# A change to a kernel

A Trainium2 kernel in raw Bass for eight cores. Each change is traced through the code before it is run; then its result is given, and at the end why.

## The inputs

From the reference program:

~~~python
kernel_name = 'mk_prb_d1_jaxref_2048_f175f1'
def setup_inputs(seed: int = 0):
    np.random.seed(seed)
    _w = jnp.asarray
    def _L0_attn_setup():
        import jax, jax.numpy as jnp
        import numpy as np
        D_MODEL = 2048
        D_INNER = 4096
        LN_EPS = 1e-05
        key = jax.random.key(seed)
        k1, k2, k3, k4 = jax.random.split(key, 4)
        B, S = (2, 4096)
        x = jax.random.normal(k1, (B, S, D_MODEL), dtype=jnp.float32)
        gamma = jnp.ones((D_MODEL,), dtype=jnp.float32)
        beta = jnp.zeros((D_MODEL,), dtype=jnp.float32)
        W_in = jax.random.normal(k2, (2 * D_INNER, D_MODEL), dtype=jnp.float32) * 0.02
        W_out = jax.random.normal(k3, (D_MODEL, D_INNER), dtype=jnp.float32) * 0.02
        dt_min, dt_max = (0.001, 0.1)
        dt = jax.random.uniform(k4, (D_INNER,), dtype=jnp.float32) * (dt_max - dt_min) + dt_min
        return {'x': x, 'gamma': gamma, 'beta': beta, 'W_in': W_in, 'W_out': W_out, 'dt': dt}
    _L0_attn_in = _L0_attn_setup()
    def _L0_ffn_setup():
        import jax, jax.numpy as jnp
        import numpy as np
        ZERO_POINT = 128.0
        def _dequant(wq, scale):
            return (wq.astype(jnp.float32) - ZERO_POINT) * scale[:, None]
        key = jax.random.key(seed)
        ks = jax.random.split(key, 7)
        H, I = (2048, 8192)
        B, S = (2, 2048)
        hidden_state = jax.random.normal(ks[0], (B, S, H), dtype=jnp.float32)
        gate_w = jax.random.randint(ks[1], (I, H), 0, 256, dtype=jnp.int32)
        up_w = jax.random.randint(ks[2], (I, H), 0, 256, dtype=jnp.int32)
        down_w = jax.random.randint(ks[3], (H, I), 0, 256, dtype=jnp.int32)
        gate_scale = jax.random.uniform(ks[4], (I,), dtype=jnp.float32) * 0.02
        up_scale = jax.random.uniform(ks[5], (I,), dtype=jnp.float32) * 0.02
        down_scale = jax.random.uniform(ks[6], (H,), dtype=jnp.float32) * 0.02
        return {'hidden_state': hidden_state, 'gate_w': gate_w, 'gate_scale': gate_scale, 'up_w': up_w, 'up_scale': up_scale, 'down_w': down_w, 'down_scale': down_scale}
    _L0_ffn_in = _L0_ffn_setup()
    _d = {
        "L0_attn_x": _L0_attn_in["x"],
        "L0_attn_gamma": _L0_attn_in["gamma"],
        "L0_attn_beta": _L0_attn_in["beta"],
        "L0_attn_W_in": _L0_attn_in["W_in"],
        "L0_attn_W_out": _L0_attn_in["W_out"],
        "L0_attn_dt": _L0_attn_in["dt"],
        "L0_ffn_gate_w": _L0_ffn_in["gate_w"],
        "L0_ffn_gate_scale": _L0_ffn_in["gate_scale"],
        "L0_ffn_up_w": _L0_ffn_in["up_w"],
        "L0_ffn_up_scale": _L0_ffn_in["up_scale"],
        "L0_ffn_down_w": _L0_ffn_in["down_w"],
        "L0_ffn_down_scale": _L0_ffn_in["down_scale"],
    }
    _x0 = _d["L0_attn_x"]
    _d["L0_attn_x"] = jax.random.normal(jax.random.fold_in(jax.random.key(seed), 1), (16, 2048, 2048), dtype=_x0.dtype)
    del _x0
    return _d
~~~

## The kernel

This version passes the check below. Parts that the changes do not touch are left out, as marked.

~~~python
import numpy as np
from contextlib import ExitStack
import concourse.bass as bass
import concourse.mybir as mybir
import concourse.bass_utils as _bu
from concourse.bass_utils import run_bass_kernel_spmd
_orig_run_command = _bu.run_command
def _run_command_ldwopt(argv, **kwargs):
    argv = [a.replace("--enable-ldw-opt=false", "--enable-ldw-opt=true")
            if isinstance(a, str) else a for a in argv]
    return _orig_run_command(argv, **kwargs)
if _bu.run_command is not _run_command_ldwopt:
# ... lines 13 to 18 left out
AX = mybir.AxisListType
D = 2048
DI = 4096
II = 8192
TPC = 4096
TILE = 1024
NT = TPC // TILE
EPS = 1e-5
H = 512
BANK = {5: 0, 3: 0, 6: 0, 2: 1, 4: 1, 7: 1, 1: 2}
FIRST = (2, 5, 1)
ORDER = (2, 5, 1, 4, 3, 7, 6)
# ... lines 31 to 82 left out
    kind, _, hc = UNITS[u]
    return kind in "bd" and (t > 1 or (t == 1 and hc < 4))
def stored(t, u):
    kind, _, hc = UNITS[u]
    return kind in "bd" and ((t == 0 and hc < 4) or (t == 1 and hc >= 4))
# ... lines 88 to 137 left out
N_GU = counts("gu")
N_G = counts("g")
def upto(table, G):
    t, gi = divmod(G, NG)
    return table[-1] * t + table[gi]
# ... lines 143 to 147 left out
def build():
    nc = bass.Bass("TRN2", target_bir_lowering=False)
    x_td = nc.dram_tensor("x_td", [TPC, D], F32, kind="ExternalInput")
    x_dt = nc.dram_tensor("x_dt", [D, TILE], F32, kind="ExternalInput")
    x_ln = nc.dram_tensor("x_ln", [NT - 1, 32, 128, 512], F32, kind="ExternalInput")
    w_a = nc.dram_tensor("w_a", [32, 128, 4096], F32, kind="ExternalInput")
    w_b = nc.dram_tensor("w_b", [16, 128, 4096], F32, kind="ExternalInput")
    w_c = nc.dram_tensor("w_c", [64, 128, 4096], I32, kind="ExternalInput")
    w_d = nc.dram_tensor("w_d", [32, 128, 4096], I32, kind="ExternalInput")
    gamma_pm = nc.dram_tensor("gamma_pm", [128, 16], F32, kind="ExternalInput")
    beta_pm = nc.dram_tensor("beta_pm", [128, 16], F32, kind="ExternalInput")
    sg_pm = nc.dram_tensor("sg_pm", [128, 64], F32, kind="ExternalInput")
    su_pm = nc.dram_tensor("su_pm", [128, 64], F32, kind="ExternalInput")
    sd_pm = nc.dram_tensor("sd_pm", [128, 16], F32, kind="ExternalInput")
    dt_pm = nc.dram_tensor("dt_pm", [128, 32], F32, kind="ExternalInput")
    out_dt = nc.dram_tensor("out_dt", [D, TPC], F32, kind="ExternalOutput")
    w_scr = nc.dram_tensor("w_scr", [len(BD_SLOT), 128, 1024], BF16)
# ... lines 165 to 171 stand in the diff
            return st.enter_context(nc.semaphore(name))
        def sems(name, n):
            return [sem(f"{name}{j}") for j in range(n)]
        def sb(name, shape, dt_):
            return st.enter_context(nc.sbuf_tensor(name, shape, dt_))
        p_m = sem("p_m")
        s_dtl = sem("s_dtl")
# ... lines 179 to 192 stand in the diff
        v_base0 = sem("v_base0")
        a_aff = sem("a_aff")
        a_stg = sem("a_stg")
        s_st = sem("s_st")
# ... lines 197 to 203 stand in the diff
        s_lo = sems("s_lo", 2)
        g_sub = sem("g_sub")
# ... lines 206 to 208 left out
        a_lo = sems("a_lo", 2)
        s_raw = sems("s_raw", R_RAW)
# ... lines 211 to 213 left out
        s_wst = sems("s_wst", R_W)
        s_wl = sems("s_wl", R_W)
        s_x = sems("s_x", 4)
        v_xs = sem("v_xs")
        s_base = sems("s_base", 8)
        s_ost = sems("s_ost", 8)
# ... lines 220 to 230 left out
        v_x3 = sem("v_x3")
        g_a = sem("g_a")
# ... lines 233 to 239 stand in the diff
        sgc = sb("sgc", [128, 64], F32)
        suc = sb("suc", [128, 64], F32)
        sdc = sb("sdc", [128, 16], F32)
        dtw = sb("dtw", [128, 32], F32)
        dts = sb("dts", [128, 4], F32)
        X = sb("X", [128, 7 * 4096], BF16)
        acc = sb("acc", [128, 16 * TILE], F32)
        hop = sb("hop", [128, 4 * 7 * H], BF16)
        W = sb("W", [128, R_W * 1024], BF16)
        raw = sb("raw", [128, R_RAW * 4096], BF16)
# ... lines 250 to 255 stand in the diff
        ln_n = LN[:, 1280:1792]
        ln_o = [LN[:, 1792:2048].bitcast(BF16), LN[:, 2048:2304].bitcast(BF16)]
        st_buf = LN[:, 768:1792]
        bst = LN[:, 1792:1984]
        mv = LN[:, 1984:2000]
        st3 = LN[:, 2000:2024]
        ve = LN[:, 2024:2032]
        nt_ = LN[:, 2032:2040]
        def xt_chunk(c):
            src = X[:, c * 4096:(c + 1) * 4096] if c < 7 else hop[:, 0:4096]
# ... lines 266 to 276 stand in the diff
        def half(buf, h):
            return buf.rearrange("p (k n) -> p k n", k=2)[:, :, h * H:(h + 1) * H]
        def both(row):
            return row.unsqueeze(1).broadcast_to([128, 2, H])
        XB = (2, 6, 7, 5)
        def xsum(m, c):
            return 4 * (1, 4, 3, 7, 6).index(m) + c + 1
        def xop(m, kt, n=1):
            return X[:, (m - 1) * 4096 + kt * H:(m - 1) * 4096 + (kt + n) * H]
        def hopm(q, m):
            o = (q * 7 + m - 1) * H
            return hop[:, o:o + H]
        def bank(G, m):
            b = BANK[m]
            return ps[G % 2][:, b * H:(b + 1) * H]
        def tmp(G, j):
            o = ((G % 2) * 2 + j) * H
            return T[:, o:o + H]
        def accq(hc, r, c):
            o = (hc + 8 * r) * TILE + c * H
            return acc[:, o:o + H]
        def blk4(j):
            return sgb[:, j * H:(j + 1) * H]
# ... lines 300 to 303 left out
            return raw[:, o:o + 1024]
        def pair_of(G):
# ... lines 306 to 311 stand in the diff
                    for i in range(3):
                        mm = e.matmul(srow(r, c // 4)[:, (c % 4) * 128:(c % 4 + 1) * 128],
# ... lines 314 to 324 stand in the diff
                    if by == "load":
                        e.wait_ge(s_wl[ring], count)
# ... lines 327 to 330 left out
                    if kind == "z" and n == 0:
                        if m in XB[::3] and t == 0:
                            e.wait_ge(a_aff, 32)
                        elif m in XB[::3]:
                            e.wait_ge(s_x[XB.index(m)], 16 * 2 * t)
                        else:
                            e.wait_ge(v_xs, 20 * 2 * t + xsum(m, 3))
                    elif kind == "p" and n == 0:
                        if m in XB[::3]:
# ... lines 340 to 349 stand in the diff
                        e.wait_ge(v_x3, G - 1)
                    elif m == 1 and G >= 2:
# ... lines 352 to 354 left out
                    elif m == 3 and kind in "zgpu":
                        e.wait_ge(v_u, upto(N_AC, G))
                    elif m == 3:
                        e.wait_ge(a_s5, upto(N_L, G))
                    elif m == 7 and kind in "zp":
                        e.wait_ge(a_y2, upto(N_ZP, G))
                    elif m == 7:
                        e.wait_ge(v_y2, upto(N_O, G))
                    elif m == 6 and kind in "zp":
                        e.wait_ge(a_x2, upto(N_ZP, G))
                    elif m == 6:
                        e.wait_ge(v_x2, upto(N_O, G))
                    w0 = ring * 1024 + half * H
                    for kt in range(nk):
                        mov = xop(m, kt) if kind in "zgpu" else hopm(kt, m)
                        mm = e.matmul(bank(G, m), W[:, w0 + kt * 128:w0 + (kt + 1) * 128], mov,
                                      start=(kt == 0 and m in FIRST), stop=(kt == nk - 1),
# ... lines 372 to 378 stand in the diff
            for kp in range(8):
                for k in (kp, kp + 8):
# ... lines 381 to 396 stand in the diff
                e.wait_ge(a_fill, A_UPTO[N])
                e.dma_start(w_scr[BD_SLOT[n]], wslot(N)).then_inc(s_wst[N % R_W], 16)
# ... lines 399 to 404 left out
            def load_x(t, which, last):
                for j in (0, 3, 2, 1):
                    m = XB[j]
                    e.wait_ge(p_m, mdone(last, m))
                    e.dma_start(X[:, (m - 1) * 4096:m * 4096], x_scr[t, which][j]).then_inc(s_x[j], 16)
            def store_out(t, hc):
                e.wait_ge(v_x3, NG * t + GI[("d", 7, hc)] + 1)
                for r in range(2):
                    k = hc + 8 * r
                    e.dma_start(out_dt[k * 128:(k + 1) * 128, t * TILE:(t + 1) * TILE],
                                acc[:, k * TILE:(k + 1) * TILE]).then_inc(s_ost[hc], 16)
            def load_base(t, hc):
                e.wait_ge(s_ost[hc], 32 * t)
                for r in range(2):
                    k = hc + 8 * r
                    e.dma_start(acc[:, k * TILE:(k + 1) * TILE], base_scr[t, k]).then_inc(s_base[hc], 16)
            def load_stat(t, i):
# ... lines 422 to 424 left out
                e.dma_start(st_buf, x_td[r0:r0 + 128, (i % 2) * 1024:(i % 2 + 1) * 1024]).then_inc(s_st, 16)
# ... lines 426 to 433 left out
            def store_ln(t, c, which):
                sbk, kp = divmod(c, 8)
# ... lines 436 to 439 left out
            def store_base(t, c):
                sbk, kp = divmod(c, 8)
                e.wait_ge(g_lb, 32 * t + c + 1)
                dst = base_scr[t + 1].rearrange("(k2 k) p (h s n) -> k p k2 h s n", k2=2, h=2, s=4)
                src = ln_x.rearrange("p (k h n) -> p k h n", k=2, h=2)
                for k2 in range(2):
                    e.dma_start(dst[kp, :, k2, :, sbk, :], src[:, k2]).then_inc(s_lb, 16)
            nxt_st = nxt_ld = 0
            for t in range(NT):
                more = t + 1 < NT
                for i, (gi, m) in enumerate(PROD):
# ... lines 451 to 460 left out
                    while nxt_st < NT * NSLOT and free_at(nxt_st) + 3 <= NM * t + i:
# ... lines 462 to 465 left out
                    if m == 2:
# ... lines 467 to 470 left out
                            load_base(t, 6)
                            load_base(t, 7)
# ... lines 473 to 482 stand in the diff
                        if kind == "u" and more:
                            store_base(t, n)
                            store_ln(t, n, 1)
                        if kind == "d" and n == 7:
                            if hc == 0 and more:
# ... lines 488 to 494 left out
                    elif m == 1:
                        if kind == "z" and n == 0 and t > 0:
                            store_out(t - 1, 6)
# ... lines 498 to 505 stand in the diff
            store_out(NT - 1, 6)
            store_out(NT - 1, 7)
            for h in range(8):
                e.wait_ge(s_ost[h], 32 * NT)
        def pool(e):
            def load_raw(f):
# ... lines 512 to 517 left out
                if kind in "zg":
                    src = w_a[2 * n + (kind == "g")]
                elif kind in "pu":
                    src = w_c[2 * n + (kind == "u")]
                elif kind == "b":
                    src = w_b[4 * n + hc // 2]
                else:
# ... lines 525 to 534 stand in the diff
            def ln_part1(t, c):
                LU = 32 * t + c
                e.wait_ge(s_lnx, 16 * (LU + 1 + LU // 8 + 1))
                mu, rs = ln_row[:, 0:256], ln_row[:, 256:512]
                n2 = ln_n.rearrange("p (k n) -> p k n", k=2)
                if LU:
                    e.wait_ge(a_lo[0], LU)
                e.tensor_tensor(n2, ln_x.rearrange("p (k n) -> p k n", k=2),
                                mu.unsqueeze(1).broadcast_to([128, 2, 256]), ALU.subtract).then_inc(g_sub, 1)
                e.wait_ge(g_sub, LU + 1)
                e.tensor_tensor(n2, n2, rs.unsqueeze(1).broadcast_to([128, 2, 256]), ALU.mult).then_inc(g_n1, 1)
                e.wait_ge(g_n1, LU + 1)
                e.tensor_tensor(ln_x, ln_x, ln_n, ALU.add).then_inc(g_lb, 1)
            def ln_part2(t, c):
                LU = 32 * t + c
                n2 = ln_n.rearrange("p (k n) -> p k n", k=2)
                e.wait_ge(a_lo[1], LU + 1)
                e.tensor_tensor(n2, n2, ln_row[:, 512:768].unsqueeze(1).broadcast_to([128, 2, 256]),
                                ALU.mult).then_inc(g_n2, 1)
            nxt = R_RAW
            for t in range(NT):
                more = t + 1 < NT
                for i, (gi, m) in enumerate(PROD):
                    kind, n, hc = SEQ[gi]
                    G = NG * t + gi
                    while nxt < len(FORMED):
                        tp, up = FORMED[nxt - R_RAW]
                        if free_at(tp * NSLOT + U_LAST[up]) + 2 > NM * t + i:
# ... lines 563 to 570 stand in the diff
                        e.wait_ge(a_s5, upto(N_L, G))
                        e.tensor_tensor(tmp(G, 0), tmp(G, 0), tmp(G, 1), ALU.add).then_inc(g_u, 1)
                    elif m == 1 and kind in "bd":
# ... lines 574 to 578 left out
                        else:
                            e.wait_ge(a_v, 2 * upto(N_D, G))
                            v0, v1 = tmp(G, 0), tmp(G, 1)
                        a11, a22 = accq(hc, 0, 0), accq(hc, 1, 1)
                        e.tensor_tensor(a11, a11, v0, ALU.add).then_inc(g_a, 1)
# ... lines 584 to 593 stand in the diff
                e.wait_ge(v_var, n + 1)
                t3 = st3[:, 8:16] if n % 2 == 0 else st3[:, 16:24]
# ... lines 596 to 614 stand in the diff
                        k = kp + 8 * k2
# ... lines 616 to 623 stand in the diff
                if LU:
                    e.wait_ge(s_lo[1], 16 * LU)
                e.activation(ln_o[1], ln_n, AF.Copy).then_inc(a_lo[1], 1)
            def ln_affine(t, c):
# ... lines 628 to 631 left out
                for k2 in range(2):
                    k = c % 8 + 8 * k2
                    ins = e.activation(ln_o[0][:, k2 * 256:(k2 + 1) * 256], ln_n[:, k2 * 256:(k2 + 1) * 256],
                                       AF.Identity, bias=bet[:, k:k + 1], scale=gam[:, k:k + 1])
                ins.then_inc(a_lo[0], 1)
            nf = 0
            nc_ = 0
            def a_fills(upto_m):
                nonlocal nf
                while nf < NT * NSLOT and free_at(nf) <= upto_m:
# ... lines 642 to 648 left out
            def piece(N, t, u, h, gi, m):
# ... lines 650 to 656 left out
                src = rawb(f, 0 if m == 3 else 3)
                dst = wslot(N)
                if kind in "bd":
                    o = (SEQ[gi][2] - hc) * H
                    src, dst = src[:, o:o + H], dst[:, h * H:(h + 1) * H]
                if kind in "zgb":
                    e.activation(dst, src, AF.Copy).then_inc(a_fill, 1)
                else:
                    e.wait_ge(a_conv, 2 * INT_UPTO[f])
                    e.activation(dst, src, AF.Copy, bias=-128.0 if m == 3 else 128.0).then_inc(a_fill, 1)
            def conv(upto_m):
                nonlocal nc_
                while nc_ < len(FORMED):
# ... lines 670 to 672 left out
                    if UNITS[u][0] in "pud":
                        e.wait_ge(s_raw[nc_ % R_RAW], 16 * (nc_ // R_RAW + 1))
                        for b in (3, 1):
                            e.activation(rawb(nc_, b), rawb(nc_, b), AF.Copy, bias=-256.0).then_inc(a_conv, 1)
                    nc_ += 1
            for t in range(NT):
                for i, (gi, m) in enumerate(PROD):
                    kind, n, hc = SEQ[gi]
                    G = NG * t + gi
                    P = pair_of(G) if kind in "zgpu" else 0
                    s0 = 1.0 if kind == "z" else sgc[:, n:n + 1]
                    s1 = 1.0 if kind == "z" else sgc[:, n + 32:n + 33]
# ... lines 685 to 691 stand in the diff
                            e.wait_ge(a_sg, 2 * upto(N_ZP, G - 2))
                        e.wait_ge(p_m, mdone(G, 2))
                        e.activation(tmp(G, 0), bank(G, 2), AF.Copy).then_inc(a_s2, 1)
                    elif m == 5 and kind in "bd":
                        e.wait_ge(p_m, mdone(G, 5))
                        e.activation(tmp(G, 1), bank(G, 5), AF.Copy).then_inc(a_s5, 1)
                    elif m == 1 and kind == "d":
                        e.wait_ge(v_v, G + 1)
                        e.activation(tmp(G, 0), tmp(G, 1), AF.Copy, scale=sd0).then_inc(a_v, 1)
                        e.wait_ge(a_v, 2 * upto(N_D, G) - 1)
# ... lines 702 to 709 stand in the diff
                        e.wait_ge(p_m, mdone(G, 3))
                        e.activation(blk4(0), bank(G, 3), AF.Silu, scale=s0).then_inc(a_x2, 1)
                    elif m == 7 and kind in "zp":
                        e.wait_ge(v_y3, G + 1)
                        e.activation(blk4(3), tmp(G, 1), AF.Silu, scale=s0).then_inc(a_sg, 1)
                    elif m == 6 and kind in "zp":
                        e.wait_ge(v_x3, G + 1)
                        e.activation(blk4(2), tmp(G, 0), AF.Silu, scale=s1).then_inc(a_sg, 1)
                    elif kind == "g" and m in (4, 3, 7, 6):
                        if m == 4:
                            e.wait_ge(v_y2, upto(N_O, G))
# ... lines 721 to 727 stand in the diff
                        else:
# ... lines 729 to 737 stand in the diff
        def dve(e):
            def newton(rsb, veb):
                e.reciprocal(rsb, rsb)
                e.drain()
                e.tensor_mul(nt_[:, :], rsb, rsb)
                e.drain()
                e.tensor_mul(nt_[:, :], nt_[:, :], veb)
                e.drain()
                e.tensor_scalar(nt_[:, :], nt_[:, :], -0.5, 1.5, ALU.mult, ALU.add)
                e.drain()
                e.tensor_mul(rsb, rsb, nt_[:, :])
                e.drain()
            mean = mv[:, :].rearrange("p (c s) -> p c s", s=2)[:, :, 0]
            var = mv[:, :].rearrange("p (c s) -> p c s", s=2)[:, :, 1]
            mu_, rs_, r2_ = st3[:, 0:8], st3[:, 8:16], st3[:, 16:24]
            def stats1(n):
# ... lines 754 to 756 left out
                e.drain()
                e.tensor_scalar(ve[:, :], var, EPS, None, ALU.add).then_inc(v_var, 1)
            def stats2(n):
# ... lines 760 to 762 left out
                e.drain()
                e.tensor_mul(ve[:, :], ve[:, :], var)
                e.drain()
                e.tensor_scalar(ve[:, :], ve[:, :], EPS, None, ALU.add).then_inc(v_var, 1)
# ... lines 767 to 799 stand in the diff
                while nfill < NT * NSLOT and free_at(nfill) <= upto_m:
                    t, n = divmod(nfill, NSLOT)
# ... lines 802 to 807 left out
            def piece(N, t, u, h, gi, m):
# ... lines 809 to 824 left out
                if m == 1:
                    e.tensor_tensor(dst, b11, b22, ALU.add).then_inc(v_fill, 1)
                elif m == 2:
                    e.tensor_tensor(dst, b21, b22, ALU.add).then_inc(v_fill, 1)
                elif m == 5:
                    e.tensor_tensor(dst, b11, b12, ALU.add).then_inc(v_fill, 1)
                elif m == 6:
                    e.tensor_tensor(dst, b21, b11, ALU.subtract).then_inc(v_fill, 1)
# ... lines 833 to 835 left out
            for kp in range(8):
                xb = xnt[kp % 2]
# ... lines 838 to 845 left out
                for h in range(2):
                    e.wait_ge(v_sub, 2 * kp + h + 1)
                    e.tensor_tensor(half(xb, h), half(xb, h), both(srow(1, h)), ALU.mult).then_inc(v_xn, 1)
                if kp:
                    e.wait_ge(a_aff, 4 * kp)
                for h in range(2):
                    e.wait_ge(v_xn, 2 * kp + h + 1)
                    e.tensor_tensor(half(x2t, h), half(xb, h), both(srow(2, h)), ALU.mult).then_inc(v_xr, 1)
                for k2 in range(2):
                    a = xk[:, k2, :]
                    e.tensor_tensor(a, a, xb[:, k2 * TILE:(k2 + 1) * TILE], ALU.add).then_inc(v_base0, 1)
            def x_sum(s, j):
                m, c = (1, 4, 3, 7, 6)[j // 4], j % 4
                def x(op):
                    return xop(op, 2 * c, 2)
                if s == 0:
                    e.wait_ge(a_aff, 32)
                elif m == 1:
                    e.wait_ge(s_x[0], 16 * s)
                    e.wait_ge(s_x[3], 16 * s)
                elif m == 4:
                    e.wait_ge(s_x[2], 16 * s)
                else:
                    e.wait_ge(s_x[1], 16 * s)
                if m == 1:
                    e.tensor_tensor(x(1), x(2), x(5), ALU.add).then_inc(v_xs, 1)
                elif m == 4:
                    e.tensor_tensor(x(4), x(7), x(2), ALU.subtract).then_inc(v_xs, 1)
                elif m == 3:
                    e.tensor_tensor(x(3), x(6), x(5), ALU.subtract).then_inc(v_xs, 1)
                elif m == 7:
                    e.wait_ge(v_xs, 20 * s + xsum(4, c))
                    e.tensor_tensor(x(7), x(7), x(5), ALU.add).then_inc(v_xs, 1)
                else:
                    e.wait_ge(v_xs, 20 * s + xsum(3, c))
                    e.tensor_tensor(x(6), x(2), x(6), ALU.add).then_inc(v_xs, 1)
# ... lines 882 to 893 stand in the diff
                return e.scalar_tensor_tensor(a, p, sdc[:, col:col + 1], a, ALU.mult, ALU.add)
            e.wait_ge(v_base0, 16)
            e.drain()
            for t in range(NT):
                more = t + 1 < NT
                for i, (gi, m) in enumerate(PROD):
# ... lines 900 to 902 left out
                    A, B = tmp(G, 0), tmp(G, 1)
                    if kind in "bd":
                        a11, a12, a21, a22 = (accq(hc, r, c) for r in range(2) for c in range(2))
                        L = upto(N_L, G)
                        if kind == "b" and n == 0 and t > 0 and m == 2:
                            e.wait_ge(s_base[hc], 32 * t)
                        if m == 1:
                            e.wait_ge(g_u, L)
                            e.wait_ge(p_m, mdone(G, 1))
                            e.tensor_tensor(B, bank(G, 1), A, ALU.subtract).then_inc(v_v, 1)
# ... lines 913 to 922 left out
                        elif m == 6:
# ... lines 924 to 926 left out
                            if kind == "b" and n == 3 and more:
                                if hc == 0:
                                    stats1(t + 1)
                                elif hc == 2:
# ... lines 931 to 951 stand in the diff
                    if m == 5:
                        e.wait_ge(a_s2, G + 1)
                        e.wait_ge(p_m, mdone(G, 5))
                        e.tensor_tensor(A, bank(G, 5), A, ALU.add).then_inc(v_u, 1)
                    elif m == 1:
                        e.wait_ge(v_u, upto(N_AC, G))
                        e.wait_ge(p_m, mdone(G, 1))
                        e.tensor_tensor(A, bank(G, 1), A, ALU.subtract).then_inc(v_v, 1)
                    elif m == 4:
                        if kind == "g":
                            e.wait_ge(p_m, mdone(G, 4))
                            e.tensor_scalar(h21, bank(G, 4), 15.0, -15.0, ALU.min, ALU.max).then_inc(v_y2, 1)
                        elif kind == "u":
                            e.wait_ge(a_y2, P + 1)
                            e.wait_ge(p_m, mdone(G, 4))
                            e.scalar_tensor_tensor(h21, bank(G, 4), w1, z21, ALU.mult, ALU.mult).then_inc(v_y2, 1)
                    elif m == 3:
                        if kind == "g":
                            e.wait_ge(p_m, mdone(G, 3))
                            e.tensor_scalar(h12, bank(G, 3), 15.0, -15.0, ALU.min, ALU.max).then_inc(v_x2, 1)
                        elif kind == "u":
                            e.wait_ge(a_x2, P + 1)
                            e.wait_ge(p_m, mdone(G, 3))
                            e.scalar_tensor_tensor(h12, bank(G, 3), w0, z12, ALU.mult, ALU.mult).then_inc(v_x2, 1)
                    elif m == 7:
                        e.wait_ge(v_v, G + 1)
                        e.wait_ge(p_m, mdone(G, 7))
                        e.tensor_tensor(B, bank(G, 7), A, ALU.add).then_inc(v_y3, 1)
                        if kind == "g":
                            e.wait_ge(v_y3, G + 1)
# ... lines 982 to 1018 stand in the diff
                        for j in range(2):
                            o = (c * 4 + 2 * hf + j) * 6
# ... lines 1021 to 1047 left out
        hc, ne = a.shape[:2]
# ... lines 1049 to 1075 left out
def kernel(**inputs):
# ... lines 1077 to 1080 left out
    parts = []
# ... lines 1082 to 1084 left out
    return np.concatenate(parts, axis=0)
~~~

## The check

Each version is built for the chip and then run in the instruction-level simulator with its race detector on. The run must end, and the outputs must be finite and agree with the reference within bounds. A version can fail by a data race, a semaphore race, a deadlock, NaN or inf, wrong values, a read of memory that it has not written, or a refusal by the build. The simulator fills memory that was never written with NaN and refuses most reads of bytes that still belong to an earlier tile.

## Change 1, to the kernel above

~~~diff
--- before.py
+++ after.py
@@ -165,7 +165,6 @@
     x_scr = nc.dram_tensor("x_scr", [NT, 2, 4, 128, 4096], BF16)
     base_scr = nc.dram_tensor("base_scr", [NT, 16, 128, TILE], F32)
     rows_scr = nc.dram_tensor("rows_scr", [NT, 4, 3, 2, 128], F32)
-    dt_scr = nc.dram_tensor("dt_scr", [2, 128], F32)
     st = ExitStack()
     with st:
         def sem(name):
@@ -179,14 +178,14 @@
         s_cst = sem("s_cst")
         s_xt = sems("s_xt", 8)
         s_xd = sems("s_xd", 8)
-        s_dt1 = sem("s_dt1")
-        s_dt2 = sem("s_dt2")
-        s_stg = sems("s_stg", 2)
+        s_stg = sems("s_stg", 4)
         v_dt = sem("v_dt")
         a_dt = sem("a_dt")
         g_id = sem("g_id")
         v_sp = sem("v_sp")
+        p_dt = sem("p_dt")
         p_rows = sem("p_rows")
+        a_rows = sem("a_rows")
         v_sub = sem("v_sub")
         v_xn = sem("v_xn")
         v_xr = sem("v_xr")
@@ -197,7 +196,6 @@
         v_bst = sem("v_bst")
         v_var = sem("v_var")
         a_sqrt = sem("a_sqrt")
-        v_rows = sem("v_rows")
         s_rows = sem("s_rows")
         s_lnx = sem("s_lnx")
         s_lb = sem("s_lb")
@@ -233,7 +231,6 @@
         a_sg = sem("a_sg")
         v_clip = sem("v_clip")
         a_sc = sem("a_sc")
-        v_hb = sem("v_hb")
         v_h = sem("v_h")
         gam = sb("gam", [128, 16], F32)
         bet = sb("bet", [128, 16], F32)
@@ -250,6 +247,7 @@
         T = sb("T", [128, 4 * H], F32)
         sgb = sb("sgb", [128, 4 * H], BF16)
         LN = sb("LN", [128, 2304], F32)
+        psx = st.enter_context(nc.psum_tensor("psx", [128, H], F32))
         ps = [st.enter_context(nc.psum_tensor(f"ps{s}", [128, 3 * H], F32)) for s in range(2)]
         ln_row = LN[:, 0:768]
         ln_x = LN[:, 768:1280]
@@ -266,11 +264,14 @@
             return src.bitcast(F32)
         xnt = [hop[:, 0:4096].bitcast(F32), hop[:, 4096:8192].bitcast(F32)]
         x2t = hop[:, 8192:12288].bitcast(F32)
-        stage = [T[:, 0:1024].bitcast(BF16), T[:, 1024:2048].bitcast(BF16)]
+        stage = [T[:, 0:1024].bitcast(BF16), T[:, 1024:2048].bitcast(BF16),
+                 hop[:, 12288:14336], LN[:, 0:1024].bitcast(BF16)]
         ident = sgb[:, 512:640]
         ones = sgb[:, 640:768]
         sp3 = [sgb[:, 768 + 32 * i:768 + 32 * i + 24] for i in range(3)]
         rem = sgb[:, 864:912].bitcast(F32)
+        dsp = [sgb[:, 912 + 2 * i:914 + 2 * i] for i in range(3)]
+        row_t = sgb[0:24, 1024:1280].bitcast(F32)
         def srow(r, h):
             j = 2 * r + h
             return ps[j // 3][:, (j % 3) * H:(j % 3 + 1) * H]
@@ -306,6 +307,12 @@
             return upto(N_GU, G) - (kind_of(G) in "gu")
         def pe(e):
             e.wait_ge(g_id, 2)
+            for j in range(2):
+                e.wait_ge(v_dt, 2 * j + 1)
+                for i in range(3):
+                    mm = e.matmul(psx[:, 0:128], dsp[i][:, j:j + 1].broadcast_to([128, 128]), ident,
+                                  start=(i == 0), stop=(i == 2), skip_group_check=True)
+                mm.then_inc(p_dt, 1)
             e.wait_ge(v_sp, 1)
             for r in range(3):
                 for c in range(8):
@@ -314,11 +321,20 @@
                                       sp3[i][:, r * 8 + c:r * 8 + c + 1].broadcast_to([128, 128]), ident,
                                       start=(i == 0), stop=(i == 2), skip_group_check=True)
             mm.then_inc(p_rows, 1)
+            def turn_rows(t):
+                e.wait_ge(g_id, 2 * t + 4)
+                e.wait_ge(v_sp, t + 2)
+                for i in range(3):
+                    mm = e.matmul(psx[0:24, 0:128], sp3[i], ident, start=(i == 0), stop=(i == 2),
+                                  skip_group_check=True)
+                mm.then_inc(p_rows, 1)
             for t in range(NT):
                 for gi, m in PROD:
                     kind, n, hc = SEQ[gi]
                     G = NG * t + gi
                     nk = 8 if kind in "zgpu" else 4
+                    if kind == "b" and n == 3 and hc == 6 and m == 2 and t + 1 < NT:
+                        turn_rows(t)
                     sl, half = SLOT_OF[(gi, m)]
                     by, count = PIECE[(t, gi, m)]
                     ring = (t * NSLOT + sl) % R_W
@@ -340,10 +356,10 @@
                             e.wait_ge(s_x[XB.index(m)], 16 * (2 * t + 1))
                         else:
                             e.wait_ge(v_xs, 20 * (2 * t + 1) + xsum(m, 3))
-                    elif kind == "b" and hc == 0 and m == 2:
-                        e.wait_ge(v_h, 48 * t + 4 * n + 4)
-                    elif kind == "d" and hc == 0 and m == 2:
-                        e.wait_ge(v_h, 48 * t + 16 + 4 * n + 4)
+                    elif kind == "b" and hc == 0:
+                        e.wait_ge(v_h, 7 * (48 * t + 4 * n + 3) + ORDER.index(m) + 1)
+                    elif kind == "d" and hc == 0:
+                        e.wait_ge(v_h, 7 * (48 * t + 16 + 4 * n + 3) + ORDER.index(m) + 1)
                     if m == 2 and G >= 2:
                         e.wait_ge(v_y3, G - 1)
                     elif m == 5 and G >= 2:
@@ -372,7 +388,7 @@
                                       skip_group_check=True)
                     mm.then_inc(p_m, 1)
         def sp(e):
-            for c in range(8):
+            for c in range(0, 8, 2):
                 e.dma_start(xt_chunk(c), x_td[c * 128:(c + 1) * 128, :]).then_inc(s_xt[c], 16)
             for src, dst in ((gamma_pm, gam), (beta_pm, bet), (sg_pm, sgc), (su_pm, suc), (sd_pm, sdc)):
                 e.dma_start(dst[:, :], src[:, :]).then_inc(s_cst, 16)
@@ -381,16 +397,14 @@
                     e.dma_start(acc[:, k * TILE:(k + 1) * TILE],
                                 x_dt[k * 128:(k + 1) * 128, :]).then_inc(s_xd[kp], 16)
             def store_rows(t):
-                e.wait_ge(v_rows, t)
+                e.wait_ge(a_rows, t)
                 for r in range(3):
-                    for h in range(2):
-                        o = r * 8 + h * 4
-                        e.dma_start(rows_scr[t][:, r, h].rearrange("s p -> p s"), st3[:, o:o + 4],
-                                    allow_slow_non_contiguous=True).then_inc(s_rows, 16)
+                    e.dma_start(rows_scr[t][:, r].rearrange("s h n -> h s n"),
+                                row_t[r * 8:(r + 1) * 8, :]).then_inc(s_rows, 16)
             for kp in range(8):
                 e.wait_ge(a_stg, 2 * (kp + 1))
                 e.dma_start(x_scr[0, 1][:, :, kp * H:(kp + 1) * H].rearrange("j p n -> p j n"),
-                            stage[kp % 2].rearrange("p (j n) -> p j n", j=4)).then_inc(s_stg[kp % 2], 16)
+                            stage[kp % 4].rearrange("p (j n) -> p j n", j=4)).then_inc(s_stg[kp % 4], 16)
             def store_slot(N):
                 t, n = divmod(N, NSLOT)
                 e.wait_ge(v_fill, V_UPTO[N])
@@ -473,10 +487,10 @@
                         if kind == "b" and n == 3:
                             if hc == 0:
                                 if t == 0:
-                                    e.wait_ge(s_stg[0], 64)
-                                    e.wait_ge(s_stg[1], 64)
+                                    for j in range(4):
+                                        e.wait_ge(s_stg[j], 32)
                                 load_x(t, 1, NG * t + GI[("g", 15, 0)])
-                            if hc == 6 and more:
+                            if hc == 7 and more:
                                 store_rows(t + 1)
                         if kind == "p" and n and more:
                             store_ln(t, n - 1, 0)
@@ -498,8 +512,8 @@
                             store_out(t - 1, 7)
                         if kind == "z" and more:
                             load_stat(t, n)
-                        if kind == "b" and n == 3 and hc == 7 and more:
-                            e.wait_ge(s_rows, 96 * (t + 1))
+                        if kind == "p" and n == 0 and more:
+                            e.wait_ge(s_rows, 48 * (t + 1))
                             load_ln(t, 0)
                         if kind == "u" and n < 31 and more:
                             load_ln(t, n + 1)
@@ -525,10 +539,12 @@
                     src = w_d[4 * n + hc // 2]
                 r = f % R_RAW
                 e.dma_start(raw[:, r * 4096:(r + 1) * 4096], src).then_inc(s_raw[r], 16)
-            e.memset(ones, 1.0).then_inc(g_id, 1)
-            e.wait_ge(g_id, 1)
-            e.affine_select(ident, ones, [[-1, 128]], ALU.is_equal, 0.0, base=0,
-                            channel_multiplier=1).then_inc(g_id, 1)
+            def identity(n):
+                e.memset(ones, 1.0).then_inc(g_id, 1)
+                e.wait_ge(g_id, 2 * n + 1)
+                e.affine_select(ident, ones, [[-1, 128]], ALU.is_equal, 0.0, base=0,
+                                channel_multiplier=1).then_inc(g_id, 1)
+            identity(0)
             e.wait_ge(s_xt[7], 16)
             for f in range(R_RAW):
                 load_raw(f)
@@ -563,8 +579,14 @@
                             break
                         load_raw(nxt)
                         nxt += 1
-                    if m == 2 and kind == "p" and more:
+                    if m == 3 and kind == "b" and n == 3 and hc == 3 and more:
+                        e.wait_ge(v_h, 7 * (48 * t + 16))
+                        identity(t + 1)
+                    elif m == 2 and kind == "p" and more and n:
                         ln_part1(t, n)
+                    elif m == 2 and kind == "u" and more and n == 0:
+                        ln_part1(t, 0)
+                        ln_part2(t, 0)
                     elif m == 2 and kind == "u" and more:
                         ln_part2(t, n)
                     elif m == 5 and kind in "bd":
@@ -584,10 +606,8 @@
                         e.tensor_tensor(a22, a22, v1, ALU.add).then_inc(g_a, 1)
         def act(e):
             e.dma_start(dtw[:, :], dt_pm[:, :]).then_inc(s_dtl, 16)
-            e.wait_ge(v_dt, 1)
-            e.dma_start(dt_scr[0].unsqueeze(1), dts[:, 0:1]).then_inc(s_dt1, 16)
-            e.wait_ge(s_dt1, 16)
-            e.dma_start(sgb[:, 0:256].bitcast(F32), dt_scr[0].partition_broadcast(128)).then_inc(s_dt1, 16)
+            for c in range(1, 8, 2):
+                e.dma_start(xt_chunk(c), x_td[c * 128:(c + 1) * 128, :]).then_inc(s_xt[c], 16)
             e.wait_ge(v_dt, 2)
             e.activation(dtw[:, :], dtw[:, :], AF.Exp, bias=dts[:, 2:3], scale=-1.0).then_inc(a_dt, 1)
             def root(n):
@@ -596,19 +616,9 @@
                 e.activation(t3, ve[:, :], AF.Sqrt).then_inc(a_sqrt, 1)
             root(0)
             root(1)
-            e.wait_ge(v_dt, 3)
-            e.dma_start(dt_scr[1].unsqueeze(1), dts[:, 1:2]).then_inc(s_dt2, 16)
-            e.wait_ge(s_dt2, 16)
-            e.dma_start(sgb[:, 256:512].bitcast(F32), dt_scr[1].partition_broadcast(128)).then_inc(s_dt2, 16)
             e.wait_ge(s_cst, 80)
             for kp in range(8):
                 xb = xnt[kp % 2]
-                e.wait_ge(v_xn, 2 * kp + 2)
-                if kp >= 2:
-                    e.wait_ge(s_stg[kp % 2], 16 * (kp // 2))
-                for k2 in range(2):
-                    o = k2 * TILE
-                    e.activation(stage[kp % 2][:, o:o + TILE], xb[:, o:o + TILE], AF.Copy).then_inc(a_stg, 1)
                 for h in range(2):
                     e.wait_ge(v_xr, 2 * kp + h + 1)
                     for k2 in range(2):
@@ -616,8 +626,14 @@
                         o = k2 * TILE + h * H
                         e.activation(xop(XB[2 * k2 + h], kp), x2t[:, o:o + H], AF.Identity,
                                      bias=bet[:, k:k + 1], scale=gam[:, k:k + 1]).then_inc(a_aff, 1)
-            e.wait_ge(s_stg[0], 64)
-            e.wait_ge(s_stg[1], 64)
+                e.wait_ge(v_xn, 2 * kp + 2)
+                if kp >= 4:
+                    e.wait_ge(s_stg[kp % 4], 16 * (kp // 4))
+                for k2 in range(2):
+                    o = k2 * TILE
+                    e.activation(stage[kp % 4][:, o:o + TILE], xb[:, o:o + TILE], AF.Copy).then_inc(a_stg, 1)
+            for j in range(4):
+                e.wait_ge(s_stg[j], 32)
             def ln_cast(t, c):
                 LU = 32 * t + c
                 e.wait_ge(g_n1, LU + 1)
@@ -685,7 +701,7 @@
                     sd0, sd1 = sdc[:, hc:hc + 1], sdc[:, hc + 8:hc + 9]
                     if m == 2:
                         if G >= 2 and kind_of(G - 2) in "gu":
-                            e.wait_ge(v_h, upto(N_GU, G - 2))
+                            e.wait_ge(v_h, 7 * upto(N_GU, G - 2))
                         elif G >= 2 and kind_of(G - 2) in "bd":
                             e.wait_ge(g_a, 2 * upto(N_L, G - 2))
                         elif G >= 2:
@@ -702,8 +718,11 @@
                         e.activation(tmp(G, 1), tmp(G, 1), AF.Copy, scale=sd1).then_inc(a_v, 1)
                     elif m == 1 and kind == "b" and n == 3 and t + 1 < NT and hc in (0, 2):
                         root(2 * (t + 1) + hc // 2)
+                    elif m == 1 and kind == "b" and n == 3 and t + 1 < NT and hc == 6:
+                        e.wait_ge(p_rows, t + 2)
+                        e.activation(row_t, psx[0:24, 0:128], AF.Copy).then_inc(a_rows, 1)
                     elif m == 4 and kind in "zp":
-                        e.wait_ge(v_h, P)
+                        e.wait_ge(v_h, 7 * P)
                         e.wait_ge(p_m, mdone(G, 4))
                         e.activation(blk4(1), bank(G, 4), AF.Silu, scale=s1).then_inc(a_y2, 1)
                     elif m == 3 and kind in "zp":
@@ -721,7 +740,7 @@
                             buf = hopm(n % 4, 7)
                         elif m == 3:
                             e.wait_ge(v_x2, upto(N_O, G))
-                            buf = hopm(n % 4, 3)
+                            buf = hopm(n % 4, 6)
                         elif m == 7:
                             e.wait_ge(v_clip, 2 * upto(N_G, G) - 1)
                             buf = tmp(G, 1)
@@ -729,9 +748,11 @@
                             e.wait_ge(v_clip, 2 * upto(N_G, G))
                             buf = tmp(G, 0)
                         e.activation(buf, buf, AF.Silu).then_inc(a_sc, 1)
-                    if kind == "p" and m == 3 and t + 1 < NT:
+                    if kind == "p" and m == 3 and n and t + 1 < NT:
                         ln_cast(t, n)
                     elif kind == "u" and m == 3 and t + 1 < NT:
+                        if n == 0:
+                            ln_cast(t, 0)
                         ln_affine(t, n)
                     conv(NM * t + i)
                     a_fills(NM * t + i)
@@ -767,33 +788,41 @@
             def stats3(n):
                 e.wait_ge(a_sqrt, 2 * n + 2)
                 newton(r2_, ve[:, :])
-                ins = e.tensor_copy(mu_, mean)
-                if n:
-                    ins.then_inc(v_rows, 1)
+                e.tensor_copy(mu_, mean)
+            def split(parts, left, src):
+                e.drain()
+                e.tensor_copy(parts[0], src)
+                e.drain()
+                e.tensor_tensor(left, src, parts[0], ALU.subtract)
+                e.drain()
+                e.tensor_copy(parts[1], left)
+                e.drain()
+                e.tensor_tensor(left, left, parts[1], ALU.subtract)
+                e.drain()
+                return e.tensor_copy(parts[2], left)
             e.wait_ge(s_dtl, 16)
-            e.tensor_reduce(dts[:, 0:1], dtw[:, :], AX.X, ALU.min).then_inc(v_dt, 1)
+            e.tensor_reduce(dts[:, 0:1], dtw[:, :], AX.X, ALU.min)
+            split([d[:, 0:1] for d in dsp], rem[:, 0:1], dts[:, 0:1]).then_inc(v_dt, 1)
+            e.wait_ge(p_dt, 1)
+            e.tensor_reduce(dts[:, 2:3], psx[:, 0:128], AX.X, ALU.min).then_inc(v_dt, 1)
+            e.wait_ge(a_dt, 1)
+            e.tensor_reduce(dts[:, 1:2], dtw[:, :], AX.X, ALU.add)
+            split([d[:, 1:2] for d in dsp], rem[:, 0:1], dts[:, 1:2]).then_inc(v_dt, 1)
+            e.wait_ge(p_dt, 2)
+            e.tensor_reduce(dts[:, 3:4], psx[:, 0:128], AX.X, ALU.add)
+            e.drain()
+            e.reciprocal(dts[:, 3:4], dts[:, 3:4])
+            e.drain()
+            e.tensor_scalar(dtw[:, :], dtw[:, :], dts[:, 3:4], None, ALU.mult)
             for c in range(8):
                 e.wait_ge(s_xt[c], 16)
                 for j in range(4):
                     o = (c * 4 + j) * 6
                     e.bn_stats(bst[:, o:o + 6], xt_chunk(c)[:, j * 512:(j + 1) * 512]).then_inc(v_bst, 1)
-            e.wait_ge(s_dt1, 32)
-            e.tensor_reduce(dts[:, 2:3], sgb[:, 0:256].bitcast(F32), AX.X, ALU.min).then_inc(v_dt, 1)
             stats1(0)
-            e.wait_ge(a_dt, 1)
-            e.tensor_reduce(dts[:, 1:2], dtw[:, :], AX.X, ALU.add).then_inc(v_dt, 1)
             stats2(0)
             stats3(0)
-            e.drain()
-            e.tensor_copy(sp3[0], st3)
-            e.drain()
-            e.tensor_tensor(rem, st3, sp3[0], ALU.subtract)
-            e.drain()
-            e.tensor_copy(sp3[1], rem)
-            e.drain()
-            e.tensor_tensor(rem, rem, sp3[1], ALU.subtract)
-            e.drain()
-            e.tensor_copy(sp3[2], rem).then_inc(v_sp, 1)
+            split(sp3, rem, st3).then_inc(v_sp, 1)
             nfill = 0
             def fills(upto_m):
                 nonlocal nfill
@@ -882,12 +911,6 @@
             fills(0)
             for j in range(20):
                 x_sum(0, j)
-            e.wait_ge(s_dt2, 32)
-            e.tensor_reduce(dts[:, 3:4], sgb[:, 256:512].bitcast(F32), AX.X, ALU.add)
-            e.drain()
-            e.reciprocal(dts[:, 3:4], dts[:, 3:4])
-            e.drain()
-            e.tensor_scalar(dtw[:, :], dtw[:, :], dts[:, 3:4], None, ALU.mult)
             def take(kind, col, a, p):
                 if kind == "b":
                     return e.tensor_tensor(a, p, a, ALU.add)
@@ -931,21 +954,20 @@
                                     stats2(t + 1)
                                 elif hc == 4:
                                     stats3(t + 1)
-                        if hc >= 2 and m in (1, 3, 6) and (kind == "b" and n == 3 or
-                                                           kind == "d" and n == 7 and more):
-                            s = 2 * t + (1 if kind == "b" else 2)
-                            j = 3 * (hc - 2) + (1, 3, 6).index(m)
-                            x_sum(s, j)
-                            if j == 17:
-                                x_sum(s, 18)
-                                x_sum(s, 19)
+                                    split(sp3, rem, st3).then_inc(v_sp, 1)
+                        if hc >= 2 and m in (1, 3) and (kind == "b" and n == 3 or
+                                                        kind == "d" and n == 7 and more):
+                            x_sum(2 * t + (1 if kind == "b" else 2), 2 * (hc - 2) + (m == 3))
                         continue
                     P = pair_of(G)
                     q = n % 4
                     c0 = 4 * (upto(N_G, G) - 1)
-                    hb0 = 5 * P - 2 * (P - (upto(N_G, G) - (kind == "g")))
+                    h0 = 7 * P
                     z12, z21, z22, z11 = (blk4(j) for j in range(4))
-                    h11, h22, h12, h21 = hopm(q, 2), hopm(q, 5), hopm(q, 3), hopm(q, 7)
+                    h11, h22, h12, h21 = hopm(q, 2), hopm(q, 5), hopm(q, 6), hopm(q, 7)
+                    if kind in "pz" and n == 0 and t + (kind == "p") > 0 and m in (2, 5, 1, 4):
+                        for j in range(2):
+                            x_sum(2 * t + (kind == "p"), 12 + 2 * (2, 5, 1, 4).index(m) + j)
                     if kind in "gu":
                         w0 = dtw[:, n:n + 1] if kind == "g" else suc[:, n:n + 1]
                         w1 = dtw[:, n + 16:n + 17] if kind == "g" else suc[:, n + 32:n + 33]
@@ -982,37 +1004,38 @@
                             e.tensor_scalar(B, B, 15.0, -15.0, ALU.min, ALU.max).then_inc(v_clip, 1)
                             e.wait_ge(a_sc, c0 + 2)
                             e.wait_ge(a_y2, P + 1)
-                            e.scalar_tensor_tensor(h21, h21, w1, z21, ALU.mult, ALU.mult).then_inc(v_hb, 1)
+                            e.scalar_tensor_tensor(h21, h21, w1, z21, ALU.mult, ALU.mult)
                             e.wait_ge(a_x2, P + 1)
-                            e.scalar_tensor_tensor(h12, h12, w0, z12, ALU.mult, ALU.mult).then_inc(v_hb, 1)
+                            e.scalar_tensor_tensor(h12, h12, w0, z12, ALU.mult, ALU.mult)
+                            e.wait_ge(a_sc, c0 + 3)
+                            e.wait_ge(a_sg, 2 * P + 1)
+                            e.scalar_tensor_tensor(h11, B, w0, z11, ALU.mult, ALU.mult).then_inc(v_h, 1)
                         elif kind == "u":
                             e.wait_ge(v_y3, G + 1)
                             e.wait_ge(a_sg, 2 * P + 1)
-                            e.scalar_tensor_tensor(h11, B, w0, z11, ALU.mult, ALU.mult).then_inc(v_hb, 1)
+                            e.scalar_tensor_tensor(h11, B, w0, z11, ALU.mult, ALU.mult).then_inc(v_h, 1)
                     elif m == 6:
                         e.wait_ge(p_m, mdone(G, 6))
                         e.tensor_tensor(A, bank(G, 6), A, ALU.add).then_inc(v_x3, 1)
                         if kind == "g":
                             e.wait_ge(v_x3, G + 1)
                             e.tensor_scalar(A, A, 15.0, -15.0, ALU.min, ALU.max).then_inc(v_clip, 1)
-                            e.wait_ge(a_sc, c0 + 3)
-                            e.wait_ge(a_sg, 2 * P + 1)
-                            e.scalar_tensor_tensor(h11, B, w0, z11, ALU.mult, ALU.mult).then_inc(v_hb, 1)
                             e.wait_ge(a_sc, c0 + 4)
                             e.wait_ge(a_sg, 2 * P + 2)
-                            e.scalar_tensor_tensor(h22, A, w1, z22, ALU.mult, ALU.mult).then_inc(v_hb, 1)
+                            e.scalar_tensor_tensor(h22, A, w1, z22, ALU.mult, ALU.mult).then_inc(v_h, 1)
                         elif kind == "u":
                             e.wait_ge(v_x3, G + 1)
                             e.wait_ge(a_sg, 2 * P + 2)
-                            e.scalar_tensor_tensor(h22, A, w1, z22, ALU.mult, ALU.mult).then_inc(v_hb, 1)
+                            e.scalar_tensor_tensor(h22, A, w1, z22, ALU.mult, ALU.mult).then_inc(v_h, 1)
                         if kind in "gu":
-                            e.wait_ge(v_hb, hb0 + (4 if kind == "g" else 2))
-                            e.tensor_tensor(hopm(q, 6), h11, h12, ALU.add)
-                            e.tensor_tensor(hopm(q, 4), h21, h11, ALU.subtract).then_inc(v_hb, 1)
-                            e.tensor_tensor(hopm(q, 1), h11, h22, ALU.add)
-                            e.wait_ge(v_hb, hb0 + (5 if kind == "g" else 3))
-                            e.tensor_tensor(h12, h12, h22, ALU.subtract)
+                            e.wait_ge(v_h, h0 + 2)
+                            e.tensor_tensor(hopm(q, 1), h11, h22, ALU.add).then_inc(v_h, 1)
+                            e.tensor_tensor(hopm(q, 4), h21, h11, ALU.subtract).then_inc(v_h, 1)
+                            e.tensor_tensor(hopm(q, 3), h12, h22, ALU.subtract).then_inc(v_h, 1)
+                            e.wait_ge(v_h, h0 + 4)
                             e.tensor_tensor(h21, h21, h22, ALU.add).then_inc(v_h, 1)
+                            e.wait_ge(v_h, h0 + 5)
+                            e.tensor_tensor(h12, h11, h12, ALU.add).then_inc(v_h, 1)
                     if kind == "g" and m == 4 and more:
                         c, hf = divmod(n, 2)
                         e.wait_ge(s_st, 16 * (16 * t + n + 1))
~~~

### Trace

1. Hunks in order.
- `dt_scr`, `s_dt1`, `s_dt2`, `v_rows` and `v_hb` go. `s_stg` grows to four, and `p_dt` and `a_rows` arrive.
- `psx` is a new [128, 512] F32 PSUM tensor.
- `stage` gets `hop[:, 12288:14336]` and `LN[:, 0:1024]`.
- `dsp` and `row_t` are new views of `sgb`.
- PE gains the dt matmuls and `turn_rows`. Its b/d hc==0 waits use `v_h` per product.
- SP loads even x chunks and stores `row_t`. The `s_rows` wait moves to p, n==0.
- Pool's `identity` is repeated per t, and the n==0 LN work moves to u.
- ACT loads odd chunks, swaps the affine and stage order, and writes `row_t`.
- DVE gains `split`, does dt early, moves x sums to p/z, and increments `v_h` seven times per pair.

2. PSUM space. `psx` is 2 KiB, one bank. `ps` is two tensors of 3 * 512 F32, six banks. The total is seven of eight. Each `bank(G, m)` stays inside one bank. Closed by the shapes.

3. The dt path. DVE reduces into `dts[:, 0:1]`; `split` opens with `e.drain()`, and three bf16 parts go to `dsp` columns 912 to 918, clear of `rem` at 864:912. PE waits `v_dt` 1 and `g_id` 2, then increments `p_dt` to 1. DVE reads `psx` and raises `v_dt` to 2. ACT waits 2, and `a_dt` lets DVE sum. The second split raises `v_dt` to 3, which is PE's `2 * j + 1` for j=1. The second matmul therefore overwrites `psx` only after DVE's first read has completed. No cycle exists, and `p_dt` 2 gates the last reduce.

4. `v_h` counts. Each g or u adds h11 (1), h22 (2), then hopm 1, 4, 3 (3, 4, 5), h21 (6) and h12 (7). ORDER is 2, 5, 1, 4, 3, 7, 6, so m=2 waits count 1, m=3 waits 5, m=6 waits 7. The in-place h21 waits `h0 + 4`, after hopm(4) has read it. h12 waits `h0 + 5`, after hopm(3) has read the old h12. For pair 16t + 4n + 3 PE's base 7*(48t + 4n + 3) agrees. h12 now lives in slot 6 for both engines (`hopm(n % 4, 6)` on ACT). The values hold: M6 takes h11 + h12 and M3 takes h12 - h22.

5. x sums. b/d hc 2 to 7 give j = 0 to 11, which covers m = 1, 4, 3. In p/z n==0, m in (2, 5, 1, 4) gives 12 to 19. m=7 and m=6 come later in ORDER, so the sums are traced before DVE waits on their products. The PE operands at m=2 and m=5 are raw loads. x(6) rewrites its operand after xsum(3, c). No deadlock there.

6. `turn_rows` inputs. Pool rebuilds `ident` after `v_h` 7*(48t + 16), so all reads of blk4(1) by z/g pairs are done. `g_id` reaches 2t + 4. DVE's `split` at b hc 4 raises `v_sp` to t + 2. PE at hc 6 waits both. ACT waits `p_rows` t + 2 before `row_t`, and its later write of blk4(1) at p0 m=4 follows that wait. Thus ident and sp3 are safe.

7. Does anything hold `row_t` until its DMA has read it? `row_t = sgb[0:24, 1024:1280]`. `blk4(2)` is `sgb[:, 1024:1536]`, so the two overlap. ACT writes `row_t` at b n=3 hc=6 m=1 and increments `a_rows`. SP waits `a_rows` at hc=7 and starts three DMAs that read it, raising `s_rows` by 48. At p n=0 m=6 ACT runs `e.activation(blk4(2), tmp(G, 0), AF.Silu, scale=s1)` after only `e.wait_ge(v_x3, G + 1)`.

8. Following that wait back: `v_x3` comes from DVE after `mdone(G, 6)`, which comes from PE after x sums, `s_x` and weight fills. `load_x(t, 1)` is issued at hc 0, before the store, and its completion says nothing about the later DMA. The `s_rows` wait sits on SP at p0 m=1. What SP issues after it is `load_ln`, whose `s_lnx` Pool first awaits at u n=0. ACT meets `g_n1` in u0's `ln_cast`, after p0 m=6 if PROD keeps units in order (its lines are left out). The weight-store route through `s_wst` concerns stored b/d slots, and the hidden fill waits are not shown to reach past `s_rows`. No printed chain from `s_rows` to ACT exists before the write. For t=0, 1 and 2 the DMA read and the ACT write are unordered, though usually several microseconds apart.

9. The other new stage buffers. `stage[2]` ends at 14336, the width of `hop`, past `x2t`'s 12288. `stage[3]` is `LN[:, 0:1024]`; `st_buf` is `LN[:, 768:1792]`, so 256 columns are shared. The kp=7 DMA reads `stage[3]`; `load_stat(0, 0)` at z n=0 m=1 writes `st_buf` by a DMA from the same SP queue. The waits `s_stg[j] >= 32` are on ACT, and SP's own come only at b n=3 hc 0. The Trainium skill's DMA page says two DMAs through one engine or queue are not ordered by it; a completion semaphore is needed.

10. Could SP learn of ACT's wait earlier? A `store_slot` waits `a_fill`, which ACT raises after its `s_stg` waits, but stored slots are b/d units, not the first z slots. Lines 422 to 424 of `load_stat` and 451 to 460 are left out, so a wait there could close this one. No printed line does. The kp=3 use is closed, since ACT waits `s_stg[3]` 16 before it refills for kp=7, and SP waits `a_stg` 16.

11. `store_rows` shapes: the destination is [2, 4, 128] and the source [8, 128], equal in elements and order (h, s, n). Whether the builder takes unequal ranks is not shown. The split of partition 8 = 2 * 4 is right in value: row r*8 + h*4 + s.

12. Weighing. Arithmetic, counts and PSUM hold. Two overlaps have no printed wait between them: `stage[3]` against `st_buf` at the start of t=0, and `row_t` against `blk4(2)` at the first p unit. The first rests partly on unseen waits; the second is plainer in the printed lines. A race report is the forecast; a refusal over the shapes of `store_rows` is the lesser risk.

Verdict before the run: it fails with a data race (chance of passing: 27 in 100).

### Result

The version failed with a data race.

~~~text
RaceCondition: Single-core race (core 0)
WRITE(sgb) without proper synchronization with prior op READ(sgb) that updates s_rows to 16, but this WRITE only waited on s_rows >= 0. The prior op is SDMA packets on HWDGE queue of SP (qSPDynamicHW) engines 0,1 (#109 on engine 0).
Prior Instruction I-81704 :  SP DMACopy out=[dt.float32@rows_scr_set+3072:[[128, 2], [768, 4], [1, 128]]] in=[dt.float32@sgb_set+512:[[1024, 8], [1, 1], [1, 128]]] queue=qSPDynamicHW mode=Copy oob_is_err=True cce_op=AluOpType.bypass single_packet=False ant_dge_precooked=False  update:S[s_rows]+=16
Current Instruction I-69674 : ACT Activation out=[dt.bfloat16@sgb_set+1024:[[2048, 128], [1, 512]]] in=[dt.float32@T_set:[[2048, 128], [1, 512]], 0, dt.float32@sgc_set+32:[[64, 128], [1, 1]], 0] func=ActivationFunctionType.Silu  update:S[a_sg]++1
~~~

## Trying a fix

Steps 7 and 8 found it: the `row_t` store on SP, first of three raising `s_rows` to 16, is the prior read; ACT's p0 write of `blk4(2)` waited for none. ACT must wait for 48 per t. Step 9's `stage[3]`/`st_buf` gap gets its wait too.

~~~diff
--- before.py
+++ after.py
@@ -512,4 +512,6 @@
                             store_out(t - 1, 7)
                         if kind == "z" and more:
+                            if t == 0 and n == 0:
+                                e.wait_ge(s_stg[3], 32)
                             load_stat(t, n)
                         if kind == "p" and n == 0 and more:
@@ -734,4 +736,6 @@
                     elif m == 6 and kind in "zp":
                         e.wait_ge(v_x3, G + 1)
+                        if kind == "p" and n == 0 and t + 1 < NT:
+                            e.wait_ge(s_rows, 48 * (t + 1))
                         e.activation(blk4(2), tmp(G, 0), AF.Silu, scale=s1).then_inc(a_sg, 1)
                     elif kind == "g" and m in (4, 3, 7, 6):
~~~

All three stores of a t are counted in 48, and SP issues them before the p units, so ACT's wait ends and orders the reads before the write. `s_stg[3]` reaches 32 from kp=3 and kp=7, both issued before the loop. Neither wait adds a cycle. The remaining risk is a fault that the first race hid, such as the moved n == 0 LN work, whose neighbouring lines are partly left out. Chance of passing: 80 in 100.

The patched version passed the check.

The run confirms that ACT's `s_rows` wait cures the reported race; the patched version was not run on a chip. The Silu at p, n=0, m=6 can no longer start before the row stores end. The same wait could stand at m=4, holding ACT earlier. The `s_stg[3]` wait was not tested alone, so its need is unproven: it may be more order than the kernel requires.

## Why change 1 failed

The Trainium skill's DMA page gives the rule: the data is known to have moved only once the completion semaphore has its full count, so a compute engine that rewrites those bytes is safe once it stands behind that count, by its own wait or through a chain of waits. SP's own wait orders only what follows from SP. Before the change the Silu was safe because the row DMAs read `st3` in `LN`. On a chip a late DMA would store Silu output as LN rows (not run).

The trace in hindsight. Steps 7 and 8 decided it. One false step: step 4 says "For pair 16t + 4n + 3"; there are 48 pairs per t (16 z/g and 32 p/u), so the pair is 48t + 4n + 3, as PE's base has it. Step 8 leaned on the unseen PROD order; the message bears it out for t=0. Step 9 puts its rule too broadly for a read followed by a write: within one ring, that is one queue of one DMA engine, a later packet's write does come after an earlier packet's read. Across engines there is no such order, and a DMA's packets may be spread over several. The doubt of step 11 is settled: the message prints the DMA, its source as 8 by 1 by 128 against 2 by 4 by 128, so the build took it. The pair of steps 9 and 10, `stage[3]` against `st_buf`, was not the one reported. The patched version orders it with a wait of its own, so its pass does not tell whether left-out lines already did.

To carry over. When a DMA's source moves into a buffer that a compute engine reuses, list every later writer of those bytes under its other names, and follow the DMA's completion semaphore to that writer's own queue.
